# A change to a kernel

A Trainium2 kernel in raw Bass. Each change is traced through the code before it is run; then its result is given, and at the end why.

## The inputs

From the reference program:

~~~python
kernel_name = 'mk_gnn_resnorm_d2_gnn_r8_2a0757'
~~~

The reference program's inputs, by name, type and shape:

~~~text
x: float32 [12500, 128]
src: int32 [200000]
dst: int32 [200000]
edge_attr_128: float32 [200000, 128]
L0_gnn_W_l: float32 [128, 128]
L0_gnn_W_r: float32 [128, 128]
L0_gnn_att: float32 [4, 32]
L0_gnn_bias: float32 [128]
L0_gnn_ln_gamma: float32 [128]
L0_gnn_ln_beta: float32 [128]
L1_gnn_W1: float32 [128, 128]
L1_gnn_b1: float32 [128]
L1_gnn_W2: float32 [128, 128]
L1_gnn_b2: float32 [128]
~~~

## The kernel

This version passes the check below. Parts that the changes do not touch are left out, as marked.

~~~python
from contextlib import ExitStack
import concourse.bass as bass
from concourse import mybir
F32 = mybir.dt.float32
I32 = mybir.dt.int32
ALU = mybir.AluOpType
ACT = mybir.ActivationFunctionType
AX = mybir.AxisListType
P = 128
D = 128
H = 4
C = D // H
T = 8
G = P * T
U = 4
UP = 10
R = 5
HC = C + 1
WC = H * HC + H
NA = 48
# ... lines 21 to 25 left out
EXTRA = 0
LAST = 2
REAL = 12500
SPAN = 2 * P
# ... lines 30 to 32 left out
class Group:
# ... lines 34 to 37 left out
    def times(self, a, b=0):
        return a * self.c + b if self.j is None else self.j * (self.u * a) + (a * self.c + b)
# ... lines 40 to 42 left out
    def at_least(self, n):
        return self.j is not None or self.c >= n
# ... lines 45 to 54 left out
def sweep(eng, groups, step, ends=None, layer=0, back=1):
# ... lines 56 to 67 left out
def walk(eng, tag, groups, step, back, extra=0, wants=()):
# ... lines 69 to 95 left out
def wait_alone(eng, waits, sem, value):
    eng.wait_ge(sem, value)
    eng.sem_inc(waits, 1)
class Chain:
    def __init__(self, eng, sem):
        self.eng, self.sem, self.base, self.n = eng, sem, 0, 0
    def at(self, base, n=0):
        self.base, self.n = base, n
    def mark(self, ins):
        self.n += 1
        ins.then_inc(self.sem, 1)
    def link(self, ins):
        self.mark(ins)
        self.eng.wait_ge(self.sem, self.base + self.n)
def build(nc, a, out, edges, groups, blocks):
    nodes, real = blocks * P, REAL
    pairs = blocks // 2
# ... lines 113 to 116 left out
    with ctx:
# ... lines 118 to 122 left out
        xr_table = nc.dram_tensor("xr_table", (nodes + P, D), F32, kind="Internal").ap()
        sums_table = nc.dram_tensor("sums_table", (nodes + P, WC), F32, kind="Internal").ap()
# ... lines 125 to 128 left out
        iota_i = sb("iota_i", [P, P], I32)
        node_row = sb("node_row", [P, P])
        ids_i = sb("ids_i", [P, blocks], I32)
        node_id = sb("node_id", [P, blocks])
# ... lines 133 to 135 left out
        att_col = sb("att_col", [P, 1])
        att_heads = sb("att_heads", [P, NA])
        first_row = sb("first_row", [1, P])
# ... lines 139 to 144 left out
        ends_i = sb("ends_i", [1, 2 * groups], I32)
        firsts = sb("firsts", [P, groups])
        first_f = sb("first_f", [1, groups])
        ones = sb("ones", [1, P])
        spans = sb("spans", [1, 2 * groups], I32)
        starts = sb("starts", [1, groups + EXTRA + 2], I32)
        spots = groups // U + LAST
        homes = sb("homes", [1, spots + 2], I32)
# ... lines 153 to 156 left out
        dst_near = [sb(f"dst_near{s}", [P, T + 2], I32) for s in range(U)]
        dst_row = [sb(f"dst_row{s}", [P, G + T], I32) for s in range(U)]
# ... lines 159 to 163 left out
        prod = sb("prod", [P, T, D])
        wmsg = [sb(f"wmsg{s}", [P, T, WC]) for s in range(2)]
        win = sb("win", [P, WC])
        dst_big, dst_rel = [sb(f"dst_big{s}", [P, T + 2]) for s in range(2)], sb("dst_rel", [P, T])
# ... lines 168 to 174 left out
        r_exp, first_node = sb("r_exp", [P, H]), sb("first_node", [P, U])
# ... lines 176 to 193 left out
        firsts_bank = pA[0][:, 0:groups]
# ... lines 195 to 197 left out
        def S(name):
            if name not in sems:
                sems[name] = nc.alloc_semaphore(name)
            return sems[name]
# ... lines 202 to 211 left out
        xr_rows = xr_table[0:nodes, :].rearrange("(q p b) d -> p q (b d)", b=2, p=P)
# ... lines 213 to 219 left out
        ring_x, ring_a = row_slots[0:2 * R], row_slots[2 * R:3 * R]
        ring_b = (slots(edge_of[0]) + slots(edge_of[1]))[0:R]
        ring_w = (slots(edge_of[0], DW) + slots(edge_of[1], DW))[0:R]
        ring_c = (slots(node_of[0]) + slots(node_of[1]))[0:R]
        ring_d = (slots(dst_row[0]) + slots(dst_row[1]))[0:R]
        ring_e = (slots(dst_row[2]) + slots(dst_row[3]))[0:R]
        def split(t):
            return t[:, :, :].rearrange("p (q b) k -> p q b k", b=2)
        xr_pair, e_self_pair, sums_pair = split(xr[:, 0:blocks, :]), split(e_self), split(sums)
        xr_of = xr[:, 0:blocks, :].rearrange("p (q b) d -> p q (b d)", b=2)
        def heads_of(t):
            return t.rearrange("p b (h c) -> p b h c", h=H)
        def two(t):
            return t[:, :].unsqueeze(1).to_broadcast([P, 2, D])
        with nc.Block() as block:
            @block.sync
            def _(sp):
                for t, n in ((w_lr[:, 0:D], "W_l"), (w_lr[:, DW:DW + D], "W_r")):
                    sp.dma_start(t, a[n]).then_inc(S("products_in"), 16)
                def load(q):
                    if q.at_least(2 * R):
                        sp.wait_ge(S("x_taken"), q.times(1, 1 - 2 * R))
                    s = q.c % (2 * R)
                    sp.dma_start(ring_x[s], x_pair[q.times(1)]).then_inc(S(f"x_in{s}"), 16)
                def store(q):
# ... lines 245 to 251 stand in the diff
                for g in range(AHEAD):
                    sp.dma_start(src_idx[g][:, :], bass.AP(a["src"].tensor, g * G, [[T, P], [1, T]]))\
                      .then_inc(S(f"src_in0{g}"), 16)
                node_loop(sp, pairs, [(load, 0), (store, 7)])
            @block.gpsimd
            def _(pool):
# ... lines 258 to 261 left out
                pool.iota(iota_i[:, :], pattern=[[1, P]], base=0, channel_multiplier=0).then_inc(S("iota_ready"), 1)
                pool.iota(ids_i[:, :], pattern=[[P, blocks]], base=0, channel_multiplier=1)\
                    .then_inc(S("iota_ready"), 1)
                def add_linear(q):
                    pool.wait_ge(S("self_summed"), q.times(1, 1))
                    e_of = e_self_pair[:, q.times(1)]
                    pool.tensor_tensor(e_of, e_of, ring_w[q.c % R][:, :, D:DW], ALU.add).then_inc(S("e_made"), 1)
                node_loop(pool, pairs, [(add_linear, 0)])
            @block.tensor
            def _(pe):
                pe.wait_ge(S("ident_ready"), 1)
                def across(q):
                    pe.wait_ge(S(f"x_in{q.c % (2 * R)}"), q.use(16, 16, 2 * R))
                    if q.at_least(2):
                        pe.wait_ge(S("xT_ready"), q.times(1, -1))
                    for b in range(2):
                        ins = pe.transpose((pT1, pT2)[q.c % 2][:, b * P:(b + 1) * P], ring_x[q.c % (2 * R)][:, b, :],
                                           ident[:, :])
                    ins.then_inc(S("x_taken"), 1)
                def product(q):
                    pe.wait_ge(S("xT_ready"), q.times(1, 1))
                    if not q.at_least(1):
                        pe.wait_ge(S("products_in"), 32)
                        pe.wait_ge(S("linear_ready"), 1)
                    if q.at_least(2):
                        pe.wait_ge(S("xr_ready"), q.times(1, -1))
                        pe.wait_ge(S("self_added"), q.times(1, -1))
                    for b in range(2):
# ... lines 290 to 298 stand in the diff
                act.dma_start(att_col[:, :], a["att"].rearrange("(p o) -> p o", o=1)).then_inc(S("att_in"), 16)
                act.preload_act_table_set("natural_log_exp_and_others")
                act.wait_ge(S("eps_made"), 1)
                act.activation(warm[:, :], eps[:, :], ACT.Copy).then_inc(S("act_ready"), 1)
                ends = a["dst"][1:1 + groups * G].rearrange("(o g e) -> o g e", o=1, e=G)
                end_of = ends_i[:, :].rearrange("o (g k) -> o g k", k=2)
# ... lines 305 to 312 stand in the diff
                    n = min(P, nodes - first)
                    act.dma_start(x1_table[first:first + n, :], win[0:n, 0:D]).then_inc(S("pad_out"), 16)
                def copy_xT(q):
                    act.wait_ge(S("x_taken"), q.times(1, 1))
                    pT = (pT1, pT2)[q.c % 2]
                    act.activation(ring_a[q.c % R], pT[:, 0:2 * P].rearrange("p (b n) -> p b n", b=2), ACT.Copy)\
                       .then_inc(S("xT_ready"), 1)
                def copy_out(q):
                    s = q.c % R
                    act.wait_ge(S("lr_ready"), q.times(1, 1))
                    if q.at_least(R):
                        act.wait_ge(S(f"xl_out{s}"), q.use(16, 0, R))
                        act.wait_ge(S("e_made"), q.times(1, 1 - R))
# ... lines 326 to 328 left out
                node_loop(act, pairs, [(copy_xT, 0), (copy_out, 1)])
                act.wait_ge(S("act_ready"), 1)
                act.wait_ge(S("pad_out"), 16 + 16 * -(-(nodes - real) // P))
            @block.vector
            def _(v):
                done = 0
                def link(ins):
                    nonlocal done
                    done += 1
                    ins.then_inc(S("node_chain"), 1)
                    v.wait_ge(S("node_chain"), done)
                v.memset(eps[:, :], EPS).then_inc(S("eps_made"), 1)
                v.memset(win[:, :], 0.0).then_inc(S("zeros_ready"), 1)
# ... lines 342 to 344 left out
                link(v.tensor_tensor(att_part, w_lr[:, 0:D], att[:, :], ALU.mult))
                link(v.tensor_reduce(w_lr[:, D:DW], att_part.rearrange("p (h c) -> p h c", h=H), AX.X, ALU.add))
                link(v.tensor_scalar(w_lr[:, D:DW], w_lr[:, D:DW], GAT_SLOPE, None, ALU.mult))
                v.sem_inc(S("linear_ready"), 1)
                link(v.tensor_scalar(att[:, :], att[:, :], 1.0 - GAT_SLOPE, None, ALU.mult))
                v.memset(one[:, :], 1.0)
                v.memset(zero[:, :], 0.0)
                v.memset(step_pen[:, :], -BIG)
# ... lines 353 to 401 stand in the diff
                    v.wait_ge(S("xr_ready"), n)
                    r = lr_bank[q.c % 2][:, :, DW:DW + D]
                    v.tensor_tensor(h_self, ring_w[q.c % R][:, :, 0:D], r, ALU.add).then_inc(S("self_added"), 1)
                    v.wait_ge(S("self_added"), n)
                    v.scalar_tensor_tensor(h_self, h_self, 0.0, two(att), ALU.max, ALU.mult).then_inc(S("self_weighed"), 1)
                def sum_self(q):
# ... lines 408 to 427 stand in the diff
            if "xl" in tables:
                for s in range(R):
                    eng.wait_ge(S(f"xl_out{s}"), 16 * (pairs // R))
# ... lines 431 to 439 left out
        def sums_of(k0, k1):
            return msets[:, k0:k1, at_sums:at_sums + 2 * WC].rearrange("p f (b k) -> p f b k", b=2)
# ... lines 442 to 446 left out
        def at_rows(table, eng, start, width):
            at = eng.snap(start, min_val=0, max_val=nodes - SPAN)
            return bass.AP(table.tensor, at * width, [[2 * width, P], [1, 2 * width]])
# ... lines 450 to 481 left out
        def load_sums(act, start, k, landed):
            act.dma_start(piece(k, at_sums, 2 * WC), at_rows(sums_table, act, start, WC)).then_inc(S(landed), 16)
# ... lines 484 to 530 left out
        def variances(v, k0, k1, tag, n):
# ... lines 532 to 539 left out
            v.tensor_scalar(st[:, :, :, 8], st[:, :, :, 7], EPS, None, ALU.add).then_inc(S(f"{tag}_var_eps"), 1)
# ... lines 541 to 543 left out
        def refine(v, k0, k1, tag, n):
# ... lines 545 to 547 left out
            v.tensor_tensor(square, guess, guess, ALU.mult).then_inc(S(f"{tag}_square"), 1)
            v.wait_ge(S(f"{tag}_square"), n)
            v.scalar_tensor_tensor(square, square, -0.5, st[:, :, :, 8], ALU.mult, ALU.mult).then_inc(S(f"{tag}_error"), 1)
            v.wait_ge(S(f"{tag}_error"), n)
            v.scalar_tensor_tensor(guess, square, 1.5, guess, ALU.add, ALU.mult).then_inc(S(f"{tag}_root"), 1)
# ... lines 553 to 556 left out
        def load_group(sp, g):
            s = g.c % U
            sp.wait_ge(S("dst_taken0"), g.times(1, 1))
            sp.dma_start(dst_near[s][:, :], bass.AP(a["dst"].tensor, g.times(G), [[T, P], [1, T + 2]]))\
              .then_inc(S(f"near_in0{s}"), 16)
            sp.dma_start(dst_row[s][:, 0:G + 2], bass.AP(a["dst"].tensor, g.times(G), [[0, P], [1, G + 2]]))\
              .then_inc(S(f"row_in0{s}"), 16)
        def load_sources(sp, g):
            s = g.c % U
            sp.wait_ge(S("src_taken0"), g.times(1, 2))
            sp.dma_start(src_idx[s][:, :], bass.AP(a["src"].tensor, g.times(G), [[T, P], [1, T]]))\
              .then_inc(S(f"src_in0{s}"), 16)
        with nc.Block() as block:
            @block.sync
            def _(sp):
                base, n, n_more, home = (sp.alloc_register(r) for r in ("sp_base", "sp_n", "sp_n_more", "sp_home"))
                sp.reg_mov(n_more, 0)
                def window(first):
                    rows_at = sp.snap(first, min_val=0, max_val=nodes - 1)
                    return bass.AP(xr_table.tensor, rows_at * D, [[D, P], [1, D]])
                def step(g, near):
                    if g.j is None and g.c >= groups:
                        return
                    if merge_phase(g) == 3:
                        m = merge_of(g)
                        sp.load([home], homes[0:1, bass.ds(m.times(1), 1)])
                        wait_alone(sp, sp_waits, S("e_out"), 16)
                        wait_alone(sp, sp_waits, S("m_residual"), m.times(1, 1))
                        load_rows(sp, home, 0, "m_rows_in")
                    s = g.c % U
# ... lines 587 to 592 stand in the diff
                    def further():
                        sp.reg_add(base, base, P)
                        sp.reg_add(n_more, n_more, 1)
                        wait_alone(sp, sp_waits, S("xr_more_used"), sp.snap(n_more, min_val=1, max_val=1 << 20))
                        sp.dma_start(xr_more[:, :], window(base)).then_inc(S("xr_more_in"), 16)
# ... lines 598 to 603 stand in the diff
                for k in range(LAST):
                    load_rows(sp, last_homes[k], 1 + k, "last_rows_in")
                for s in range(BACK):
                    sp.wait_ge(S(f"rows_free0{s}"), groups // U + 1)
                    sp.dma_start(src_idx[s][:, :], bass.AP(a["src"].tensor, s * G, [[T, P], [1, T]]))\
                      .then_inc(S(f"src_in1{s}"), 16)
            @block.gpsimd
            def _(pool):
                tables_stored(pool, ("xl",))
                with pool.Fori(0, groups // U) as j:
                    for s in range(U):
                        wait_alone(pool, pool_waits, S(f"src_in0{s}"), j * 16 + 16)
                        wait_alone(pool, pool_waits, S(f"rows_free0{s}"), j + 1)
                        for t in range(T):
                            pool.indirect_dma_start(rows[s][:, t, 0:DW], None, xl_table[:, :],
                                                    bass.IndirectOffsetOnAxis(ap=src_idx[s][:, t:t + 1], axis=0))\
                                .then_inc(S(f"gathered0{s}"), 16)
            @block.tensor
            def _(pe):
# ... lines 623 to 627 left out
                pe.sem_inc(S("xr_more_used"), 1)
                pe.sem_inc(S("node_more_used"), 1)
                pe.sem_inc(S("edge_more_used"), 1)
                pe.sem_inc(S("m_residual"), 1)
# ... lines 632 to 639 left out
                def targets(g, span):
# ... lines 641 to 645 left out
                    def further():
# ... lines 647 to 652 left out
                        pe.sem_inc(S("node_more_used"), 1)
# ... lines 654 to 671 left out
                def sum_up(g, span):
# ... lines 673 to 679 left out
                    def further():
# ... lines 681 to 684 left out
                        pe.sem_inc(S("summed"), 1)
# ... lines 686 to 689 left out
                    if not (g.j is None and g.c + 2 >= groups):
                        ins = turn_pens(g + 2)
                    ins.then_inc(S("summed"), 1)
                def pick_last(g):
                    wait_alone(pe, pe_waits, S("win_ready"), count(n_win))
                    pe.matmul(pick, last_node[:, g.c % U:g.c % U + 1], win[:, :], start=True, stop=True)\
# ... lines 696 to 706 left out
                def step(g, near):
                    more = not (g.j is None and g.c >= groups)
                    beyond = not (g.j is None and g.c + 1 >= groups)
                    if not g.at_least(1):
# ... lines 711 to 716 stand in the diff
                    if more:
                        pe.wait_ge(S("run_ready"), g.times(1, 1))
                        run_h = by_head(run)
# ... lines 720 to 730 left out
                    if g.at_least(1):
# ... lines 732 to 734 left out
                    if not g.at_least(1):
                        turn_pens(g + 1).then_inc(S("first_turned"), 1)
                    if g.at_least(1):
# ... lines 738 to 740 left out
                sweep(pe, groups, step, spans)
            @block.scalar
            def _(act):
                n, n_win, n_out, node = (act.alloc_register(r) for r in ("act_n", "act_n_win", "act_n_out", "act_node"))
                act.reg_mov(n_win, 0)
                act.reg_mov(n_out, 0)
# ... lines 747 to 753 stand in the diff
                    act.dma_start(t[:, :], a[of]).then_inc(S("late_in"), 16)
                act.dma_start(b1[:, :], a["b1"].rearrange("(p o) -> p o", o=1)).then_inc(S("late_in"), 16)
                act.dma_start(e_table.rearrange("(q p b) h -> p q (b h)", p=P, b=2),
                              e_self[:, :, :].rearrange("p (q b) h -> p q (b h)", b=2)).then_inc(S("e_out"), 16)
                def merge_load(m):
                    wait_alone(act, act_waits, S("win_out"), count(n_out) + 16)
                    load_sums(act, home, 0, "m_sums_in")
                def next_home(m):
                    act.load([home], homes[0:1, bass.ds(m.times(1, 1), 1)])
# ... lines 763 to 768 left out
                def merge_out(m, k, start):
                    act.wait_ge(S("m_b_offset"), m.times(1, 1))
                    act.wait_ge(S("x1_out"), m.times(16, 16))
# ... lines 772 to 780 stand in the diff
                        act.wait_ge(S("h_ready"), g.times(2, half + 1))
                        act.activation(relu_h[0][:, k:k + 4, :], h, ACT.Relu, scale=1.0 - GAT_SLOPE)\
                           .then_inc(S("relu_ready"), 1)
# ... lines 784 to 786 left out
                def keep(g, span, between):
                    def visit(k):
# ... lines 789 to 791 left out
                        act.wait_ge(S("win_out"), count(n_out))
                        act.activation(win[:, :], pA[k][:, 0:WC], ACT.Copy).then_inc(S("win_ready"), 1)
                        if k == 0 and not (g.j is None and g.c + 2 >= groups):
# ... lines 795 to 798 left out
                        at = act.snap(node, min_val=0, max_val=nodes - 1)
                        act.dma_start(bass.AP(sums_table.tensor, at * WC, [[WC, P], [1, WC]]), win[:, :])\
                           .then_inc(S("win_out"), 16)
# ... lines 802 to 814 left out
                def enlarge(g):
                    act.wait_ge(S(f"near_in0{g.c % U}"), g.use(16, 16))
                    act.activation(dst_big[g.c % 2][:, :], dst_near[g.c % U][:, :], ACT.Copy, scale=BIG).then_inc(S("big_made"), 1)
# ... lines 818 to 830 left out
                def step(g, near):
                    later = not (g.j is None and g.c + 2 >= groups)
                    if not g.at_least(1):
                        for first in (g, g + 1):
                            enlarge(first)
                            distance(first)
                            node_one_hot(first)
# ... lines 838 to 844 left out
                    if not (g.j is None and g.c + 1 >= groups):
# ... lines 846 to 848 left out
                    def exp_now():
                        if not (g.j is None and g.c >= groups):
# ... lines 851 to 857 left out
                    if g.at_least(1):
                        keep(g + -1, near(g + -1), exp_now)
                    else:
# ... lines 861 to 866 stand in the diff
                    if merge_phase(g) == 4:
                        merge_out(merge_of(g), 0, home)
                        next_home(merge_of(g))
                sweep(act, groups, step, spans)
                last_homes = act_last[:] = [act.alloc_register(f"act_home{k}") for k in range(LAST)]
                act.load(last_homes, homes[0:1, spots - LAST:spots])
                act.reg_add(n_out, n_out, 16)
                wait_alone(act, act_waits, S("win_out"), count(n_out))
# ... lines 875 to 877 left out
            def _(v):
# ... lines 879 to 883 left out
                for s in range(U):
                    v.sem_inc(S(f"rows_free0{s}"), 1)
                v.sem_inc(S("dst_taken0"), U)
                v.sem_inc(S("src_taken0"), U)
# ... lines 888 to 897 stand in the diff
                    first, ids = first_node[:, s:s + 1], dst_row[s][:, 1:1 + G].rearrange("n (p t) -> n p t", t=T)
                    def further():
# ... lines 900 to 902 left out
                        v.tensor_scalar(first, first, float(P), None, ALU.add).then_inc(S("more_chain"), 1)
                        v.wait_ge(S("more_chain"), count(n_hide))
                        v.tensor_scalar(in_tiles(node_more), ids, first, None, ALU.is_equal).then_inc(S("node_more_made"), 1)
# ... lines 906 to 908 left out
                    v.tensor_tensor(last_node[:, s:s + 1], first, dst_row[s][:, G:G + 1], ALU.is_equal)
                def prepare(g):
                    big = dst_big[g.c % 2]
                    v.wait_ge(S("big_made"), g.times(1, 1))
                    v.tensor_tensor(by_head(step_pen)[:, :, 1:T], big[:, 1:T].unsqueeze(1).to_broadcast([P, H, T - 1]),
                                    big[:, 2:T + 1].unsqueeze(1).to_broadcast([P, H, T - 1]), ALU.subtract)\
                     .then_inc(S("src_taken0"), 1)
                    v.tensor_scalar(pen_first[g.c % 2][:, :], big[:, 1:T + 1], big[:, 0:1], -1.0, ALU.subtract, ALU.mult)
                    v.tensor_scalar(pen_last[g.c % 2][:, :], big[:, 1:T + 1], big[:, T + 1:T + 2], None, ALU.subtract)
                    v.tensor_tensor(is_last[g.c % 2][:, :], big[:, 1:T + 1], big[:, 2:T + 2], ALU.not_equal)\
                     .then_inc(S("pens_made"), 1)
                def maxima(g):
# ... lines 921 to 923 left out
                    v.tensor_tensor(by_head(logit), by_head(products), linear, ALU.add).then_inc(S("logits_made"), 1)
# ... lines 925 to 927 left out
                    v.tensor_tensor_scan(run[:, ::-1], step_pen[:, :0:-1], fwd[:, ::-1], -BIG,
                                         ALU.add, ALU.max).then_inc(S("run_ready"), 1)
                def weigh(g):
# ... lines 931 to 933 left out
                    v.tensor_tensor(heads[:, :, :, 0:C], rows[s][:, :, 0:D].rearrange("p t (h c) -> p t h c", h=H),
                                    weights.rearrange("p h t -> p t h").unsqueeze(3).to_broadcast([P, T, H, C]), ALU.mult)\
                     .then_inc(S(f"rows_free0{s}"), 1)
                def carry(g):
                    if g.at_least(1):
# ... lines 939 to 941 left out
                        v.tensor_tensor(by(carried), by(pick), r_exp[0:1, :].unsqueeze(2).to_broadcast([1, H, HC]),
                                        ALU.mult).then_inc(S("carried_made"), 1)
                        v.wait_ge(S("carried_made"), g.times(1, 1))
                        v.tensor_tensor(first_message, first_message, carried[:, 0:H * HC], ALU.add)
                def across(g):
# ... lines 947 to 949 left out
                    v.tensor_tensor_scan(carry_f[:, 1:P + 1], row_pen[:, 0, :], pT1[0:H, 0:P], carry_f[:, 0:1],
                                         ALU.add, ALU.max)
                    v.tensor_tensor_scan(carry_b[:, P - 1::-1], row_pen[:, 1, ::-1], pT1[0:H, 2 * P - 1:P - 1:-1],
# ... lines 953 to 959 stand in the diff
                                                        near_row.unsqueeze(1).to_broadcast([P, T, P]), ALU.is_equal)
                    def further():
# ... lines 962 to 965 left out
                        v.tensor_scalar(dst_rel[:, :], dst_rel[:, :], -float(P), None, ALU.add)\
# ... lines 967 to 970 left out
                def shift(g):
                    w = wmsg[g.c % 2]
                    v.wait_ge(S("carry_back"), g.times(1, 1))
                    v.tensor_tensor(from_f[:, :, :], back[:, 0:H].unsqueeze(2).to_broadcast([P, H, T]),
                                    pen_first[g.c % 2][:, :].unsqueeze(1).to_broadcast([P, H, T]), ALU.add)
                    soft.link(v.tensor_tensor(from_b[:, :, :], back[:, H:2 * H].unsqueeze(2).to_broadcast([P, H, T]),
                                              pen_last[g.c % 2][:, :].unsqueeze(1).to_broadcast([P, H, T]), ALU.add))
                    soft.link(v.tensor_tensor(top[:, :, :], from_f[:, :, :], by_head(run), ALU.max))
                    soft.link(v.tensor_tensor(top[:, :, :], top[:, :, :], from_b[:, :, :], ALU.max))
                    v.tensor_tensor(w[:, :, H * HC:WC], top[:, :, :].rearrange("p h t -> p t h"),
                                    is_last[g.c % 2][:, :].unsqueeze(2).to_broadcast([P, T, H]), ALU.mult)
                    v.tensor_tensor(shifted[:, :, T], from_f[:, :, 0], top[:, :, 0], ALU.subtract)
                    v.tensor_tensor(shifted[:, :, 0:T], by_head(logit), top[:, :, :], ALU.subtract)\
# ... lines 984 to 1010 left out
                def clear_neighbours(m):
                    n = (blocks + 1) * P - m.c * clear if m.j is None else clear
                    v.tensor_copy(neigh_t[:, bass.ds(m.times(clear), min(n, clear))], zero[:, :].to_broadcast([P, min(n, clear)]))
                def step(g, near):
                    last = g + -1
                    more = not (g.j is None and g.c >= groups)
                    if not g.at_least(1):
# ... lines 1018 to 1023 stand in the diff
                    if not (g.j is None and g.c + 1 >= groups):
                        further_one_hots(g + 1, near(g + 1))
                    if g.at_least(1):
# ... lines 1027 to 1029 left out
                    if not (g.j is None and g.c + 2 >= groups):
                        first_of(g + 2)
                    if g.at_least(1):
                        edge_one_hot(last, near(last))
                    if not (g.j is None and g.c + 1 >= groups):
# ... lines 1035 to 1070 left out
        with nc.Block() as block:
# ... lines 1072 to 1080 left out
            def _(act):
# ... lines 1082 to 1087 left out
                for f in range(LAST):
                    wait_alone(act, act_waits, S("last_made"), 1 + f)
                    wait_alone(act, act_waits, S("x1_out"), 16 * (spots - LAST + 1 + f))
                    act.dma_start(at_rows(x1_table, act, act_last[f], D), piece(1 + f, at_out)).then_inc(S("x1_out"), 16)
                wait_alone(act, act_waits, S("x1_out"), 16 * spots + 16)
                n64 = act.alloc_register("act_n64")
                act.reg_mov(n64, 64)
                def rest_scales(start, n, n16):
# ... lines 1096 to 1099 left out
                    act.sem_inc(S("rest_ready"), 1)
# ... lines 1101 to 1113 left out
            def _(v):
# ... lines 1115 to 1149 left out
                def rest_steps(start, n, n16):
                    links = [0]
                    def link(ins):
                        links[0] += 1
                        ins.then_inc(S(f"rest_link{links[0]}"), 1)
                        wait_alone(v, v_waits, S(f"rest_link{links[0]}"), n())
                    wait_alone(v, v_waits, S("rest_ready"), n())
                    link(weights_in(v, 0, 1, link))
                    v.sem_inc(S("rest_exp_in"), 1)
# ... lines 1159 to 1188 left out
        with nc.Block() as block:
            @block.sync
            def _(sp):
                sp.dma_start(dst_all, bass.AP(a["dst"].tensor, 1, [[T, P], [G, groups], [1, T]])).then_inc(S("dsts_in"), 16)
# ... lines 1193 to 1195 left out
                def load(g, parts=P):
                    s = g.c % U
                    sp.wait_ge(S("neigh_summed"), g.times(1, 1))
                    if g.at_least(BACK):
                        sp.dma_start(src_idx[s][:, :], bass.AP(a["src"].tensor, g.times(G), [[T, P], [1, T]]))\
                          .then_inc(S(f"src_in1{s}"), 16)
                    src = bass.AP(a["edge_attr"].tensor, g.times(G * D), [[T * D, parts], [1, T * D]])
                    sp.dma_start(attr[s][0:parts].rearrange("p t d -> p (t d)"), src).then_inc(S(f"attr_in{s}"), 16)
# ... lines 1204 to 1226 left out
            def _(pe):
                n, n_sum = pe.alloc_register("pe1_n"), pe.alloc_register("pe1_n_sum")
                pe.reg_mov(n_sum, 0)
                pe.sem_inc(S("neigh_summed"), U)
# ... lines 1231 to 1236 left out
                pe.sem_inc(S("x1_used"), U)
                pe.sem_inc(S("z_made"), 2)
# ... lines 1239 to 1283 left out
            def _(act):
                act.sem_inc(S("normed"), 1)
                act.sem_inc(S("rows_out"), 32)
# ... lines 1287 to 1317 left out
                act.sem_inc(S("left_done"), 1)
                def finish_left(start, n, n16):
# ... lines 1320 to 1329 left out
                    act.sem_inc(S("left_done"), 1)
                left_over(act, "act1l", finish_left, left, P)
            @block.vector
            def _(v):
# ... lines 1334 to 1336 left out
                v.sem_inc(S("added"), U)
                v.sem_inc(S("hT_made"), 1)
                v.sem_inc(S("act_made"), 1)
# ... lines 1340 to 1354 left out
                def mark_further(g, span):
                    def further():
                        v.reg_add(n_sum, n_sum, 1)
                        v.reg_add(at, at, P)
                        v.tensor_scalar(rel_more, rel_more, -float(P), None, ALU.add).then_inc(S("rel_more"), 1)
# ... lines 1360 to 1362 left out
                        v.tensor_tensor(nodes_from(at), nodes_from(at), more_bank, ALU.add).then_inc(S("more_added"), 1)
# ... lines 1364 to 1368 left out
                def add(g, span):
# ... lines 1370 to 1373 left out
                def hidden(of, start, ready):
                    v.scalar_tensor_tensor(of, across_bank, 2.0, nodes_from(start), ALU.mult, ALU.add).then_inc(S(ready), 1)
                def leaky_of(of, ready):
                    v.scalar_tensor_tensor(of, of, MLP_SLOPE, z_bank, ALU.mult, ALU.max).then_inc(S(ready), 1)
# ... lines 1378 to 1428 left out
def kernel(**inputs):
# ... lines 1430 to 1433 left out
    src, dst = np.asarray(inputs["src"]), np.asarray(inputs["dst"])
    n, edges = x.shape[0], src.shape[0]
    blocks = -(-(n + 1) // (2 * UP * P)) * 2 * UP
    groups = -(-edges // (U * G)) * U
# ... lines 1438 to 1457 left out
~~~

## The check

Each version is built for the chip and then run in the instruction-level simulator with its race detector on. The run must end, and the outputs must be finite and agree with the reference within bounds. A version can fail by a data race, a semaphore race, a deadlock, NaN or inf, wrong values, a read of memory that it has not written, or a refusal by the build. The simulator fills memory that was never written with NaN and refuses most reads of bytes that still belong to an earlier tile. The race detector takes semaphore waits and drains, with what follows from them, as order. Queue order serves between TensorE's matmuls and transposes, except in the row-tile case below; on another engine it does not order a compute instruction's write after an earlier compute instruction's read, whatever the distance. It also counts as data races, when nothing orders them, two engines on one PSUM bank and 32-partition quadrant, reads included; two matmuls from different row tiles of one tiling mode into one bank and quadrant; and two Pool instructions in which different Q7 cores both read or both write the same 16 partitions, the cores being counted from each operand's start partition. A wait on an engine's compute instruction covers its earlier compute instructions. Most reads of SBUF or PSUM bytes last written under another tensor's name are refused, padding included.

## Change 1, to the kernel above

~~~diff
--- before.py
+++ after.py
@@ -245,7 +245,7 @@
                     s = q.c % R
                     sp.wait_ge(S("xl_ready"), q.times(1, 1))
                     sp.dma_start(xl_pair[q.times(1)], ring_w[s]).then_inc(S(f"xl_out{s}"), 16)
-                    if s == R - 1:
+                    if s == R - 1 and q.c % UP < R:
                         sp.wait_ge(S("xr_ready"), q.times(1, 1))
                         sp.dma_start(xr_rows[:, bass.ds(q.times(1, 1 - R), R), :], xr_of[:, bass.ds(q.times(1, 1 - R), R), :])\
                           .then_inc(S("xr_out"), 16)
@@ -290,9 +290,10 @@
                         ins = pe.matmul(lr_bank[q.c % 2][:, b, 0:DW + D], ring_a[q.c % R][:, b, :], w_lr[:, :],
                                         start=True, stop=True)
                     ins.then_inc(S("lr_ready"), 1)
+                    if q.j is None and q.c == 2:
+                        pe.wait_ge(S("first_ready"), 1)
+                        pe.matmul(firsts_bank, ones[:, :], first_f[:, :], start=True, stop=True).then_inc(S("first_spread"), 1)
                 node_loop(pe, pairs, [(across, 0), (product, 1)])
-                pe.wait_ge(S("first_ready"), 1)
-                pe.matmul(firsts_bank, ones[:, :], first_f[:, :], start=True, stop=True).then_inc(S("first_spread"), 1)
             @block.scalar
             def _(act):
                 act.dma_start(att[:, :], a["att"].partition_broadcast(P)).then_inc(S("att_in"), 16)
@@ -305,8 +306,6 @@
                 with nc.allow_non_contiguous_dma(reason="one number of each group"):
                     act.dma_start(end_of[:, :, 0:1], ends[:, :, 0:1]).then_inc(S("ends_in"), 16)
                     act.dma_start(end_of[:, 0:groups - 1, 1:2], ends[:, 0:groups - 1, G - 1:G]).then_inc(S("ends_in"), 16)
-                    act.dma_start(end_of[:, groups - 1:groups, 1:2],
-                                  a["dst"][edges:edges + 1].rearrange("(o g e) -> o g e", o=1, e=1)).then_inc(S("ends_in"), 16)
                 act.wait_ge(S("zeros_ready"), 1)
                 act.dma_start(xr_table[nodes:nodes + P, :], win[:, 0:D]).then_inc(S("pad_out"), 16)
                 for first in range(real, nodes, P):
@@ -353,49 +352,21 @@
                 v.memset(carried[:, :], 0.0)
                 v.memset(carry_f[:, :], -BIG)
                 v.memset(carry_b[:, :], -BIG)
-                def numbers_of_nodes():
-                    v.wait_ge(S("iota_ready"), 2)
-                    v.tensor_copy(node_row[:, :], iota_i[:, :])
-                    link(v.tensor_copy(node_id[:, :], ids_i[:, :]))
-                    link(v.tensor_scalar(first_row[:, :], node_row[0:1, :], 0.0, None, ALU.is_equal))
-                def spans_of_groups():
-                    v.wait_ge(S("ends_in"), 48)
-                    pair_of = [t[:, :].rearrange("o (g k) -> o g k", k=2) for t in (ends_i, spans)]
-                    link(v.tensor_copy(spans[:, :], ends_i[:, :]))
-                    v.memset(ones[:, :], 1.0)
-                    v.tensor_copy(first_f[:, :], pair_of[0][:, :, 0]).then_inc(S("first_ready"), 1)
-                    link(v.tensor_tensor(pair_of[1][:, :, 1], pair_of[0][:, :, 1], pair_of[0][:, :, 0], ALU.subtract))
-                    link(v.tensor_scalar(pair_of[1][:, :, 1], pair_of[1][:, :, 1], 7, None, ALU.arith_shift_right))
-                def starts_of_steps():
-                    passed, limits, step_on = (prod[:, :, :].rearrange("p t d -> p (t d)")[0:1, k:k + groups + EXTRA] for k in (0, 256, 512))
-                    v.memset(limits, -float(real))
-                    v.memset(step_on, -float(P))
-                    link(v.memset(starts[:, 0:1], 0))
-                    link(v.tensor_scalar(limits[:, 0:groups - 1], first_f[:, 1:groups], -1.0, None, ALU.mult))
-                    link(v.tensor_tensor_scan(passed, step_on, limits, 0.0, ALU.add, ALU.max))
-                    v.tensor_scalar(starts[:, 1:groups + EXTRA], passed[:, 0:groups + EXTRA - 1], -float(nodes - P), -1.0,
-                                    ALU.max, ALU.mult)
-                    rest = starts[:, groups + EXTRA + 1:groups + EXTRA + 2]
-                    link(v.tensor_scalar(rest, passed[:, groups + EXTRA - 1:groups + EXTRA], float(real + P - 1), None, ALU.add))
-                    link(v.tensor_scalar(rest, rest, 7, None, ALU.arith_shift_right))
-                    link(v.tensor_scalar(starts[:, groups + EXTRA:groups + EXTRA + 1], passed[:, groups + EXTRA - 1:groups + EXTRA],
-                                         -1.0, None, ALU.mult))
-                def homes_of_merges():
-                    passed, limits, step_on = (prod[:, :, :].rearrange("p t d -> p (t d)")[0:1, k:k + spots] for k in (768, 832, 896))
-                    v.memset(limits, -float(real))
-                    v.memset(step_on, -float(SPAN))
-                    link(v.memset(homes[:, 0:1], 0))
-                    link(v.tensor_scalar(limits[:, 0:groups // U], first_f[:, 0:groups:U], -1.0, None, ALU.mult))
-                    link(v.tensor_tensor_scan(passed, step_on, limits, 0.0, ALU.add, ALU.max))
-                    v.tensor_scalar(homes[:, 1:spots], passed[:, 0:spots - 1], -float(nodes - SPAN), -1.0, ALU.max, ALU.mult)
-                    rest = homes[:, spots + 1:spots + 2]
-                    link(v.tensor_scalar(rest, passed[:, spots - 1:spots], float(real + SPAN - 1), None, ALU.add))
-                    link(v.tensor_scalar(rest, rest, 8, None, ALU.arith_shift_right))
-                    link(v.tensor_scalar(homes[:, spots:spots + 1], passed[:, spots - 1:spots], -1.0, None, ALU.mult))
-                def columns_of_heads():
-                    link(v.memset(att_heads[:, :], 0.0))
-                    for h in range(H):
-                        link(v.tensor_copy(att_heads[C * h:C * (h + 1), h:h + 1], att_col[C * h:C * (h + 1), :]))
+                v.wait_ge(S("iota_ready"), 2)
+                v.tensor_copy(node_row[:, :], iota_i[:, :])
+                link(v.tensor_copy(node_id[:, :], ids_i[:, :]))
+                link(v.tensor_scalar(first_row[:, :], node_row[0:1, :], 0.0, None, ALU.is_equal))
+                v.wait_ge(S("ends_in"), 32)
+                pair_of = [t[:, :].rearrange("o (g k) -> o g k", k=2) for t in (ends_i, spans)]
+                v.memset(ends_i[:, 0:1], 0)
+                v.memset(ends_i[:, 2 * groups - 1:2 * groups], real - 1)
+                link(v.scalar_tensor_tensor(pair_of[0][:, 1:groups, 0], pair_of[0][:, 0:groups - 1, 1], 1.0, pair_of[0][:, 1:groups, 0],
+                                            ALU.add, ALU.min))
+                link(v.tensor_copy(spans[:, :], ends_i[:, :]))
+                v.memset(ones[:, :], 1.0)
+                v.tensor_copy(first_f[:, :], pair_of[0][:, :, 0]).then_inc(S("first_ready"), 1)
+                link(v.tensor_tensor(pair_of[1][:, :, 1], pair_of[0][:, :, 1], pair_of[0][:, :, 0], ALU.subtract))
+                link(v.tensor_scalar(pair_of[1][:, :, 1], pair_of[1][:, :, 1], 7, None, ALU.arith_shift_right))
                 def hidden_self(q):
                     n = q.times(1, 1)
                     h_self = ring_d[q.c % R]
@@ -408,20 +379,11 @@
                     v.wait_ge(S("self_weighed"), q.times(1, 1))
                     v.tensor_reduce(e_self_pair[:, q.times(1)], heads_of(ring_d[q.c % R]), AX.X, ALU.add)\
                      .then_inc(S("self_summed"), 1)
-                    if q.j is None and q.c == 0:
-                        numbers_of_nodes()
-                    if q.j is None and q.c == 2:
-                        spans_of_groups()
                     if q.j is None and q.c == 4:
-                        starts_of_steps()
-                    if q.j is None and q.c == 6:
-                        homes_of_merges()
-                    if q.j is None and q.c == 7:
-                        columns_of_heads()
+                        v.wait_ge(S("first_spread"), 1)
+                        v.tensor_copy(firsts[:, :], firsts_bank)
                 node_loop(v, pairs, [(hidden_self, 0), (sum_self, 1)])
                 v.wait_ge(S("e_made"), pairs)
-                v.wait_ge(S("first_spread"), 1)
-                v.tensor_copy(firsts[:, :], firsts_bank)
         def tables_stored(eng, tables):
             if "xr" in tables:
                 eng.wait_ge(S("xr_out"), 16 * (pairs // R))
@@ -587,6 +549,8 @@
                     load_group(sp, g)
                     span = near(g)
                     if not g.at_least(1):
+                        for q in range(R, pairs, UP):
+                            sp.dma_start(xr_rows[:, q:q + R, :], xr_of[:, q:q + R, :]).then_inc(S("xr_out"), 16)
                         tables_stored(sp, ("xr", "xl"))
                     sp.dma_start(xr_win[s][:, :], window(span[0])).then_inc(S(f"xr_in{s}"), 16)
                     sp.reg_mov(base, span[0])
@@ -598,6 +562,8 @@
                     further_windows(sp, n, span, further)
                     if not (g.j is None and g.c + AHEAD >= groups):
                         load_sources(sp, g + AHEAD)
+                    if not g.at_least(1):
+                        sp.wait_ge(S("homes_made"), 1)
                 sweep(sp, groups, step, spans)
                 last_homes = [sp.alloc_register(f"sp_home{k}") for k in range(LAST)]
                 sp.load(last_homes, homes[0:1, spots - LAST:spots])
@@ -711,6 +677,7 @@
                         turn_pens(g).then_inc(S("first_turned"), 1)
                         sources(g)
                         targets(g, near(g))
+                        pe.wait_ge(S("heads_made"), 1)
                         attend(g)
                     if beyond:
                         sources(g + 1)
@@ -747,7 +714,6 @@
                 count = lambda r: act.snap(r, min_val=1, max_val=1 << 20)
                 home = act.alloc_register("act_home")
                 act.sem_inc(S("x1_out"), 16)
-                act.load([home], homes[0:1, 0:1])
                 for t, of in ((bias, "bias"), (gamma, "gamma"), (beta, "beta"), (b2, "b2")):
                     act.dma_start(t[:, :], a[of].partition_broadcast(P)).then_inc(S("late_in"), 16)
                 for t, of in ((w1, "W1"), (w2, "W2")):
@@ -772,9 +738,11 @@
                     scaled(act, k, piece(k, at_out), out_of_bank[k]).then_inc(S("m_b_normed"), 1)
                     wait_alone(act, act_waits, S("m_b_normed"), m.times(1, 1))
                     act.dma_start(at_rows(x1_table, act, start, D), piece(k, at_out)).then_inc(S("x1_out"), 16)
-                zeros = bass.AP(sums_table.tensor, 0, [[WC, P], [P * WC, blocks + 1], [1, WC]])
-                act.dma_start(zeros, win[:, :].unsqueeze(1).to_broadcast([P, blocks + 1, WC]))\
-                   .then_inc(S("win_out"), 16)
+                for first in range(real, nodes + P, P):
+                    n_pad = min(P, nodes + P - first)
+                    act.dma_start(sums_table[first:first + n_pad, :], win[0:n_pad, :]).then_inc(S("sums_padded"), 16)
+                act.wait_ge(S("sums_padded"), 16 * -(-(nodes + P - real) // P))
+                act.sem_inc(S("win_out"), 16)
                 def relu(g):
                     for half, k in enumerate(range(0, T, 4)):
                         h = ph[0][:, k:k + 4, :]
@@ -861,6 +829,8 @@
                         exp_now()
                         act.wait_ge(S("first_turned"), 2)
                         take_pens()
+                        act.wait_ge(S("homes_made"), 1)
+                        act.load([home], homes[0:1, 0:1])
                     if later:
                         node_one_hot(g + 2)
                         enlarge(g + 2)
@@ -888,10 +858,42 @@
                 soft = Chain(v, S("soft_chain"))
                 v.tensor_copy(near_row, node_row[:, :]).then_inc(S("near_row_made"), 1)
                 v.wait_ge(S("near_row_made"), 1)
+                def constants_of_layers():
+                    head = Chain(v, S("head_chain"))
+                    link = head.link
+                    link(v.memset(att_heads[:, :], 0.0))
+                    for h in range(H):
+                        link(v.tensor_copy(att_heads[C * h:C * (h + 1), h:h + 1], att_col[C * h:C * (h + 1), :]))
+                    v.sem_inc(S("heads_made"), 1)
+                    passed, limits, step_on = (prod[:, :, :].rearrange("p t d -> p (t d)")[0:1, k:k + spots] for k in (768, 832, 896))
+                    v.memset(limits, -float(real))
+                    v.memset(step_on, -float(SPAN))
+                    link(v.memset(homes[:, 0:1], 0))
+                    link(v.tensor_scalar(limits[:, 0:groups // U], first_f[:, 0:groups:U], -1.0, None, ALU.mult))
+                    link(v.tensor_tensor_scan(passed, step_on, limits, 0.0, ALU.add, ALU.max))
+                    v.tensor_scalar(homes[:, 1:spots], passed[:, 0:spots - 1], -float(nodes - SPAN), -1.0, ALU.max, ALU.mult)
+                    rest = homes[:, spots + 1:spots + 2]
+                    link(v.tensor_scalar(rest, passed[:, spots - 1:spots], float(real + SPAN - 1), None, ALU.add))
+                    link(v.tensor_scalar(rest, rest, 8, None, ALU.arith_shift_right))
+                    link(v.tensor_scalar(homes[:, spots:spots + 1], passed[:, spots - 1:spots], -1.0, None, ALU.mult))
+                    v.sem_inc(S("homes_made"), 1)
+                    passed, limits, step_on = (prod[:, :, :].rearrange("p t d -> p (t d)")[0:1, k:k + groups + EXTRA] for k in (0, 256, 512))
+                    v.memset(limits, -float(real))
+                    v.memset(step_on, -float(P))
+                    link(v.memset(starts[:, 0:1], 0))
+                    link(v.tensor_scalar(limits[:, 0:groups - 1], first_f[:, 1:groups], -1.0, None, ALU.mult))
+                    link(v.tensor_tensor_scan(passed, step_on, limits, 0.0, ALU.add, ALU.max))
+                    v.tensor_scalar(starts[:, 1:groups + EXTRA], passed[:, 0:groups + EXTRA - 1], -float(nodes - P), -1.0,
+                                    ALU.max, ALU.mult)
+                    rest = starts[:, groups + EXTRA + 1:groups + EXTRA + 2]
+                    link(v.tensor_scalar(rest, passed[:, groups + EXTRA - 1:groups + EXTRA], float(real + P - 1), None, ALU.add))
+                    link(v.tensor_scalar(rest, rest, 7, None, ALU.arith_shift_right))
+                    link(v.tensor_scalar(starts[:, groups + EXTRA:groups + EXTRA + 1], passed[:, groups + EXTRA - 1:groups + EXTRA],
+                                         -1.0, None, ALU.mult))
                 def first_of(g):
                     s = g.c % U
                     v.wait_ge(S(f"row_in0{s}"), g.use(16, 16))
-                    v.tensor_tensor(first_node[:, s:s + 1], node_id[:, 0:1], dst_row[s][:, 1:2], ALU.add)\
+                    v.tensor_tensor(first_node[:, s:s + 1], node_id[:, 0:1], firsts[:, bass.ds(g.times(1), 1)], ALU.add)\
                      .then_inc(S("first_made"), 1)
                 def further_one_hots(g, span):
                     s = g.c % U
@@ -953,7 +955,7 @@
                                          -BIG, ALU.add, ALU.max).then_inc(S("carry_ready"), 1)
                 def edge_one_hot(g, span):
                     s = g.c % U
-                    v.tensor_tensor(dst_rel[:, :], dst_near[s][:, 1:T + 1], dst_row[s][:, 1:2].to_broadcast([P, T]),
+                    v.tensor_tensor(dst_rel[:, :], dst_near[s][:, 1:T + 1], firsts[:, bass.ds(g.times(1), 1)].to_broadcast([P, T]),
                                     ALU.subtract).then_inc(S("dst_taken0"), 1)
                     wait_alone(v, v_waits, S("dst_taken0"), g.times(1, U + 1))
                     one_hot = lambda k: v.tensor_tensor(edge_of[k][:, :, :], dst_rel[:, :].unsqueeze(2).to_broadcast([P, T, P]),
@@ -1018,6 +1020,7 @@
                         prepare(g)
                         first_of(g)
                         first_of(g + 1)
+                        constants_of_layers()
                         further_one_hots(g, near(g))
                     if more:
                         maxima(g)
~~~

### Trace

**Step 1. The hunks.**
- a) `store`: the xr_table store fires only where `q.c % UP < R`. Touches `xr_out`.
- b) PE: the `firsts_bank` matmul moves from after `node_loop` into `product` at `q.c == 2`.
- c) ACT: the third `ends_in` DMA is gone.
- d) DVE block 1: node numbers and spans now precede the node loop. Two memsets and a min rewrite `ends_i`. `starts`, `homes` and `att_heads` leave. `firsts` is copied at `sum_self(4)`.
- e) SP block 2: the other `xr_rows` stores are issued in the first step, before `tables_stored`.
- f) SP: `sp.wait_ge(S("homes_made"), 1)` at the end of the first step.
- g) PE: waits `heads_made` before `attend(g)`.
- h) ACT: the `home` load moves into the first step behind `homes_made`. The zero fill of sums_table becomes padding rows only, on `sums_padded`.
- i) DVE block 2: `constants_of_layers` builds `att_heads`, `homes`, `starts`. `first_of` and `edge_one_hot` use `firsts`.
- j) DVE step 0 calls `constants_of_layers()` after `first_of(g + 1)`.

**Step 2. Sizes.** `blocks = ceil(12501/2560)*20 = 100`, so pairs = 50 and nodes = 12800. UP = 10, R = 5.

**Step 3. Do the xr stores still cover all 50 pairs?** Block 1 fires at q = 4, 14, 24, 34, 44, covering 0-4, 10-14 up to 40-44. Block 2 runs `range(5, 50, 10)`: 5, 15, 25, 35, 45, five pairs each. That is ten DMAs and `xr_out` = 160, the value `16 * (pairs // R)` asks for. SP waits for it before loading `xr_win`, and the count is a total over all of them, so sharing one semaphore is harmless.

**Step 4. Is `xr` overwritten in block 2 while the late stores read it?** Its other names are in left-out lines. If `neigh_t` shared those bytes, a clear placed after `maxima(0)` would be behind `xr_out`, the `xr_win` load and the PE's work. The call of `clear_neighbours` is not printed, so this stays open without a finding.

**Step 5. Block 1 progress around `first_ready`.** DVE waits `ends_in` 32; ACT issues exactly two DMAs of 16 before its node loop. DVE raises `first_ready` before its own loop. PE reaches `product(2)`, finds it at 1, and issues the matmul. DVE asks for `first_spread` at `sum_self(4)`, after PE work that needs nothing from that point. No cycle. Whether pA[0] shares a bank with pT1 or pT2 is in left-out lines.

**Step 6. The values in `ends_i`.** The memsets write element 0 and element 2·groups−1, both after the wait of 32; the last has no DMA writer now. The `scalar_tensor_tensor` reads ends 0..groups−2 and firsts 1..groups−1, disjoint from both memsets. Its `link` waits on `node_chain` and covers the memsets before `tensor_copy(spans, ends_i)`. With dst in order, each first is at most the group's own first edge, so no span is negative. The last end is 12499. Legal and initialised.

**Step 7. Constants in block 2.** `constants_of_layers` needs `att_col`, `first_f` and `prod`. The scan and shifts are linked through `head_chain` just as they were through `node_chain`. Scratch at 768, 832, 896 and at 0, 256, 512 lies apart provided groups stays within 256. Whether another engine uses `prod` then is unprinted. The function itself waits only on its own chain, so it finishes once it is entered.

**Step 8. When is it entered?** DVE's first step reads in order: `prepare(g)`, `first_of(g)`, `first_of(g + 1)`, `constants_of_layers()`. With g = 0:
- `prepare(0)` waits `big_made` ≥ 1, raised by ACT's `enlarge(0)`, which waits `near_in00` ≥ 16.
- `first_of(0)` waits `row_in00` ≥ 16.
- `first_of(1)` has s = 1 and waits `row_in01` ≥ `use(16, 16)` = 16 on its first use.

Only past that last wait does DVE reach `v.sem_inc(S("homes_made"), 1)`.

**Step 9. Who raises `row_in01`?** The printed incrementer is `load_group`, `.then_inc(S(f"row_in0{s}"), 16)`, called from SP's `step` as `load_group(sp, g)`. With g = 0 it loads slot 0 only: `near_in00` and `row_in00`. Slot 1 is loaded by the call with g = 1, in SP's second step.

Does SP preload group 1? The SP body of block 2 stands in full when the printed lines are joined with the diff's context: register set-up, `window`, `step`, `sweep` and the loads after it. There is no `load_group` before the sweep, and `step(0)` has no `load_group` of `g + 1`. In block 1, SP's early loads for the groups are `src_idx` only, on `src_in0{g}`; there `dst_row` serves as rings d and e.

**Step 10. What does SP do between the two loads?** `step(0)`: `load_group(0)` (dst_taken0 was seeded with U = 4, so its wait for 1 passes), five xr stores, `tables_stored`, the `xr_win` load, further windows, `load_sources`, then the new

`if not g.at_least(1): sp.wait_ge(S("homes_made"), 1)`

With j None and c = 0, `at_least(1)` is false, so the wait is emitted. It precedes `step(1)` on SP's own stream, so `load_group(1)` cannot be issued until `homes_made` is 1.

**Step 11. Following the cycle.** SP waits for `homes_made`. DVE raises it after `first_of(1)`. DVE waits for `row_in01`. SP raises `row_in01` by `load_group(1)`, after its `homes_made` wait. Each waits for the other on every schedule; no timing breaks it, since the waits are in program order on their sequencers.

Might a left-out line raise `homes_made` or `row_in01`? `homes_made` is a name new in this diff and its only increment is the DVE one. A second incrementer of `row_in0{s}` would spoil the count `g.use(16, 16)`, which fits one load per use.

ACT stops too: its first step calls `enlarge(g + 1)`, waiting for `near_in01`, from the same missing load. PE then waits at `heads_made`, which is also inside `constants_of_layers`.

**Step 12. Before the change.** `homes` was made in block 1, and SP went from `step(0)` to `step(1)` without needing DVE past `first_of(1)`. The new wait closes the loop.

**Step 13. Remaining places.** The PE `heads_made` wait and the ACT `homes_made` wait would be met if DVE went on. The pad rows start at 12500 and run to 12928 in four DMAs, and the wait is 16·ceil(428/128) = 64, which agrees. `firsts` is written in block 1 before its new reads.

**Step 14. Weighing.** The open questions (`prod`, `xr` aliasing, pA[0]) rest on unprinted lines. The SP/DVE cycle is certain, is printed in full, and stops the start of block 2 before the group sweep gets past its first step. The forecast is a hang: SP at `homes_made`, DVE at `row_in01`.

Verdict before the run: it deadlocks (chance of passing: 4 in 100).

### Result

The version deadlocked.

~~~text
DeadlockException: Deadlock detected!
simulate(): machine quiescent with 12 timeline(s) still parked — deadlock:
  Core 0: SP waits for DVE, DVE waits for SP.
  The program has branches, so an instruction said to be still to come may never run.
  Core 0: SP is stuck at I-1205 (RegisterMove, just before kernel.py:60): homes_made (Sem153) is 0 and must be >= 1. DVE I-3545 (EventSemaphore, just before kernel.py:881) would add 1, but comes 16 instructions after I-3518, where DVE is stuck.
  Core 0: DVE is stuck at I-3518 (TensorTensor, kernel.py:896): row_in01 (Sem155) is 0 and must be >= 16. SP I-1228 (DMACopy, kernel.py:524) would add 16, but comes 7 instructions after I-1205, where SP is stuck; 1 more instruction would add to it.
  Core 0: PL is stuck at I-1685 (EventSemaphore, just before kernel.py:584): src_in02 (Sem157) is 0 and must be >= 16. SP I-1267 (DMA
~~~

## Trying a fix

Steps 8 to 11 found it: SP is stuck at `homes_made` (0, needs 1), DVE at `row_in01` (0, needs 16). The producer of `homes_made` needs no load, so `constants_of_layers()` goes ahead of DVE's first load wait; the SP, ACT and PE waits stay.

~~~diff
--- before.py
+++ after.py
@@ -1018,8 +1018,8 @@
                     more = not (g.j is None and g.c >= groups)
                     if not g.at_least(1):
+                        constants_of_layers()
                         prepare(g)
                         first_of(g)
                         first_of(g + 1)
-                        constants_of_layers()
                         further_one_hots(g, near(g))
                     if more:
~~~

DVE now reaches `homes_made` and `heads_made` on its own chain, so SP can issue `load_group(1)`. The scratch in `prod` was already used during block 1's node loop, which speaks against sharing bytes with `xr`. No count or space changes. The first fault may hide others: a merge that reads sums_table rows no window has written yet, now that the full zero fill is gone, or late stores of `xr` against a left-out alias. A pass is likelier than not. Chance of passing: 66 in 100.

The patched version produced NaN or inf.

~~~text
NonfiniteError: sums_table has 34816 nan elements, 100%
~~~

### A second try, on top of the first

The first try cured the deadlock; a second fault it hid now shows. 34816 is 256 x 136, that is `SPAN` rows of `WC`: one whole `load_sums` read of sums_table, with no row written. `homes[0]` is 0, and so is `homes[1]`, bounded by first node 0. Merge 0 therefore likely loads rows 0 to 255 before group 0's window is stored. The old fill gave it zeros; the change's loop `range(real, nodes + P, P)` pads only from 12500. A repair must zero these first `SPAN` rows too and count them: two more DMAs, six in all, so the wait is 96. The full fill need not return: later merges likely start at or before a first node four groups back, with windows stored ahead.

~~~diff
--- before.py
+++ after.py
@@ -739,8 +739,8 @@
                     wait_alone(act, act_waits, S("m_b_normed"), m.times(1, 1))
                     act.dma_start(at_rows(x1_table, act, start, D), piece(k, at_out)).then_inc(S("x1_out"), 16)
-                for first in range(real, nodes + P, P):
+                for first in (*range(0, SPAN, P), *range(real, nodes + P, P)):
                     n_pad = min(P, nodes + P - first)
                     act.dma_start(sums_table[first:first + n_pad, :], win[0:n_pad, :]).then_inc(S("sums_padded"), 16)
-                act.wait_ge(S("sums_padded"), 16 * -(-(nodes + P - real) // P))
+                act.wait_ge(S("sums_padded"), 16 * (SPAN // P + -(-(nodes + P - real) // P)))
                 act.sem_inc(S("win_out"), 16)
                 def relu(g):
~~~

Rows 0 to 255 are zero before ACT raises `win_out`, so merge 0 reads what the full fill gave it, and every window store comes after the wait of 96. The risk left is a later merge whose 256 rows run past the last stored window, which needs three groups to advance by under 128 nodes. Late `xr` stores and left-out aliases also remain open. Chance of passing: 76 in 100.

The patched version passed the check.

The run confirms that both faults are gone under this check: the block gets past its first step, and no unwritten row of sums_table is read. The patch cures them, though it was not run on a chip. It gives back two DMAs of zero fill and puts `constants_of_layers()` before `prepare(0)`. The forecast's margin of three groups under 128 nodes rests on left-out merge steps; it is a guess, and the pass holds for these inputs. That the failing read was merge 0's rests on left-out steps too: the message gives only its size and that no row of it was written, and the pass with just rows 0 to 255 zeroed bears it out.

## Why change 1 failed

The rule behind the deadlock is in the code: a wait holds back everything after it in its own stream. The Trainium skill's page on debugging hangs names an unsatisfiable set of semaphore waits as a cause, and its DMA page puts a DMA's wait on the issuing sequencer. Before the change, `homes` came from block 1, and the end of that block stood between it and its readers. A chip would hang too (not run).

The second fault is about coverage. A fill may shrink to the padding only if every other row is stored before its first read. The windows do tile the real nodes, but a merge reads all `SPAN` rows from its home, stored or not. The full fill protected that read. The order that was kept did not: the first 16 of `win_out` come from a bare `sem_inc` after the padding, before any window had been stored. What a chip would find in those rows was not tried; NaN there is how the simulator marks unwritten memory.

The trace in hindsight. The forecast was right about the deadlock. Steps 8 to 11 decided it, and they hold. The trace missed the second fault. Step 13 checked that the pad rows and their count of 64 agree, but did not ask who reads the rows below 12500 before a window is stored there, although step 1 had listed that the zero fill became padding only.

Step 7's bound is too loose: the slices at 768, 832 and 896 lie 64 apart and hold `spots` = groups // U + 2 numbers each, so they stay apart only up to 248 groups, not 256. Recounted: 50 pairs, ten xr stores and 160 hold; four pad DMAs and 64 hold for the version traced, and the patched version has six and 96.

Step 5's order is borne out, since DVE got past its `first_spread` wait into the second block. Step 11's stops of ACT and PE lean partly on left-out bodies, and the printed message shows neither. The doubts of steps 4, 5 and 7 about `xr`, pA[0] and `prod` rested on left-out lines; the patched version keeps those lines of the change and met the check.

To carry over. When a constant's computation moves into a later block and gains a semaphore, list every wait that its producer meets before the increment, and check that nothing which meets one of them, such as the next group's load, is issued only after a wait on that semaphore, directly or through another engine. When a change shrinks a fill, list every read of the rows it no longer covers and find the store that comes before each.
